# A change to a kernel

A Trainium2 kernel in Tile for eight cores. Each change is traced through the code before it is run; then its result is given, and at the end why.

## The inputs

From the reference program:

~~~python
kernel_name = 'mk_prb_d1_jaxref_r8_989fe9'
_drawn_inputs = setup_float32
def setup_float32(seed: int=0):
    np.random.seed(seed)
    _w = jnp.asarray
    def _L0_attn_setup():
        import jax, jax.numpy as jnp
        import numpy as np
        H = 16
        TOPK_RATIO = 0.05
        LN_EPS = 1e-05
        def _layernorm(t, gamma, beta):
            mu = t.mean(-1, keepdims=True)
            var = t.var(-1, keepdims=True)
            return (t - mu) * jax.lax.rsqrt(var + LN_EPS) * gamma + beta
        key = jax.random.key(0)
        ks = jax.random.split(key, 4)
        B, N, C = (2, 256, 128)
        x = jax.random.normal(ks[0], (B, N, C), dtype=jnp.float32)
        Wqkv = jax.random.normal(ks[1], (3 * C, C), dtype=jnp.float32) * (1.0 / np.sqrt(C))
        Wproj = jax.random.normal(ks[2], (C, C), dtype=jnp.float32) * (1.0 / np.sqrt(C))
        return {'x': x, 'Wqkv': Wqkv, 'bqkv': jnp.zeros((3 * C,), jnp.float32), 'q_gamma': jnp.ones((C // H,), jnp.float32), 'q_beta': jnp.zeros((C // H,), jnp.float32), 'k_gamma': jnp.ones((C // H,), jnp.float32), 'k_beta': jnp.zeros((C // H,), jnp.float32), 'alpha': jnp.full((H,), 0.5, jnp.float32), 'Wproj': Wproj, 'bproj': jnp.zeros((C,), jnp.float32)}
    _L0_attn_in = _L0_attn_setup()
    def _L0_ffn_setup():
        import jax, jax.numpy as jnp
        import numpy as np
        NUM_OPS, B, T, D = (8, 8, 64, 128)
        key = jax.random.key(0)
        k1, k2, k3, k4 = jax.random.split(key, 4)
        x = jax.random.normal(k1, (B, T, D), dtype=jnp.float32)
        W = jax.random.normal(k2, (NUM_OPS, D, D), dtype=jnp.float32) * 0.02
        b = jnp.zeros((NUM_OPS, D), dtype=jnp.float32)
        logits = 0.001 * jax.random.normal(k3, (NUM_OPS,), dtype=jnp.float32)
        u = jax.random.uniform(k4, (NUM_OPS,), dtype=jnp.float32, minval=1e-06, maxval=1.0 - 1e-06)
        return {'x': x, 'W': W, 'b': b, 'logits': logits, 'u': u}
    _L0_ffn_in = _L0_ffn_setup()
    _d = {'L0_attn_x': _L0_attn_in['x'], 'L0_attn_Wqkv': _L0_attn_in['Wqkv'], 'L0_attn_bqkv': _L0_attn_in['bqkv'], 'L0_attn_q_gamma': _L0_attn_in['q_gamma'], 'L0_attn_q_beta': _L0_attn_in['q_beta'], 'L0_attn_k_gamma': _L0_attn_in['k_gamma'], 'L0_attn_k_beta': _L0_attn_in['k_beta'], 'L0_attn_alpha': _L0_attn_in['alpha'], 'L0_attn_Wproj': _L0_attn_in['Wproj'], 'L0_attn_bproj': _L0_attn_in['bproj'], 'L0_ffn_W': _L0_ffn_in['W'], 'L0_ffn_b': _L0_ffn_in['b'], 'L0_ffn_logits': _L0_ffn_in['logits'], 'L0_ffn_u': _L0_ffn_in['u']}
    _x0 = _d['L0_attn_x']
    _d['L0_attn_x'] = jax.random.normal(jax.random.fold_in(jax.random.key(0), 1), (32, 256, 128), dtype=_x0.dtype)
    del _x0
    return _d
def setup_float32(seed=0):
    import zlib
    import numpy as np
    out = dict(_drawn_inputs(seed))
    spreads = {'L0_attn_bqkv': (0.0, 0.1),
     'L0_attn_q_gamma': (1.0, 0.2),
     'L0_attn_q_beta': (0.0, 0.1),
     'L0_attn_k_gamma': (1.0, 0.2),
     'L0_attn_k_beta': (0.0, 0.8),
     'L0_attn_alpha': (0.5, 0.6),
     'L0_attn_bproj': (0.0, 0.1),
     'L0_ffn_b': (0.0, 0.1)}
    factors = {}
    for name, (base, spread) in spreads.items():
        noise = np.random.default_rng([zlib.crc32(name.encode()), seed]).standard_normal(out[name].shape)
        drawn = base * np.exp(spread * noise) if base else spread * noise
        out[name] = jnp.asarray(drawn.astype(out[name].dtype))
    for name, factor in factors.items():
        out[name] = (out[name] * factor).astype(out[name].dtype)
    return out
def setup_inputs():
    return {k: jnp.asarray(v).astype(jnp.bfloat16) for k, v in setup_float32(0).items()}
~~~

## The kernel

This version passes the check below.

~~~python
import numpy as np
import ml_dtypes
import concourse.bass as bass
from concourse import mybir
F32, F16, BF16, F32R, U16 = mybir.dt.float32, mybir.dt.float16, mybir.dt.bfloat16, mybir.dt.float32r, mybir.dt.uint16
ALU = mybir.AluOpType
AF = mybir.ActivationFunctionType
AX = mybir.AxisListType
NB = 4
SCALE = 1.0 / float(np.sqrt(8.0))
EPS = 1e-5
def input_shard_spec():
    return {"L0_attn_x": (("core_a", "core_b", "hbm"), None, None)}
def kernel(tc, ins, outs):
    nc = tc.nc
    V, A, G, T, S = nc.vector, nc.scalar, nc.gpsimd, nc.tensor, nc.sync
    x, out = ins["L0_attn_x"], outs[0]
    blk = (np.arange(128)[:, None] // 8 == np.arange(128)[None, :] // 8).astype(np.float32)
    eye = np.eye(128, dtype=np.float32)
    sel = np.zeros((128, 4, 128), np.float32)
    for g in range(4):
        for j in range(4):
            for d in range(8):
                sel[32 * g + 8 * j + d, j, 32 * g + d] = 1.0
    selq = sel.copy()
    for g in range(4):
        selq[:, :, 32 * g + 16:32 * g + 24] = sel[:, :, 32 * g:32 * g + 8]
    coefs = np.repeat(np.array([-0.5, -0.5, -0.5, -0.5, 2.0 ** -14, 16.0], np.float16)[:, None], 1024, 1)
    c16 = nc.inline_tensor(np.concatenate([eye, eye - blk / 8, blk], 1).astype(np.float16), name="c16")
    cs16 = nc.inline_tensor(np.stack([sel, selq], 1).reshape(128, 1024).astype(np.float16), name="cs16")
    nexp = np.kron(np.eye(32, dtype=np.float32), -np.ones((1, 8), np.float32))
    nexp = np.kron(np.eye(2, dtype=np.float32), nexp)
    cn16 = nc.inline_tensor(np.concatenate([nexp, 0 * nexp]).astype(np.float16), name="cn16")
    ck16 = nc.inline_tensor(coefs, name="ck16")
    with (
        tc.sbuf_pool(name="const", bufs=1) as cp,
        tc.sbuf_pool(name="batch", bufs=2) as bp,
        tc.sbuf_pool(name="work", bufs=4) as wp,
        tc.psum_pool(name="ps", bufs=1) as pp,
        tc.tile_pool(name="dram", bufs=1, space=bass.MemoryType.DRAM) as dp,
    ):
        xts = [cp.tile([128, 2, 128], BF16, name=f"xt{b}") for b in range(NB)]
        S.dma_start(out=xts[0][:], in_=x[0].rearrange("(p t) c -> p t c", t=2))
        wq = cp.tile([128, 3, 128], BF16, name="wq")
        A.dma_start(out=wq[:], in_=ins["L0_attn_Wqkv"].rearrange("(s o) c -> o s c", s=3))
        k16 = cp.tile([128, 3, 128], F16, name="k16")
        S.dma_start(out=k16[:], in_=c16[:, :].rearrange("p (a b) -> p a b", a=3))
        ident, cmat, bmask = k16[:, 0, :], k16[:, 1, :], k16[:, 2, :]
        A.preload_act_table_set("natural_log_exp_and_others")
        rw = cp.tile([1, 640], BF16, name="rw")
        off, o = {}, 0
        for nm in ("L0_attn_bqkv", "L0_attn_q_gamma", "L0_attn_k_gamma", "L0_attn_q_beta", "L0_attn_k_beta",
                   "L0_attn_alpha", "L0_ffn_logits", "L0_ffn_u"):
            n = ins[nm].shape[0]
            off[nm] = (o, n)
            o += n
        def row(nm, lo=0, n=None):
            a, m = off[nm]
            return rw[0:1, a + lo:a + lo + (m if n is None else n)]
        def load_row(eng, nm):
            eng.dma_start(out=row(nm), in_=ins[nm][:].unsqueeze(0))
        load_row(S, "L0_attn_bqkv")
        bavg = cp.tile([128, 128], F32R, name="bavg")
        for nm in ("L0_attn_k_gamma", "L0_attn_k_beta", "L0_attn_q_gamma", "L0_attn_q_beta"):
            load_row(S, nm)
        ksel = cp.tile([128, 2, 4, 128], F16, name="ksel")
        S.dma_start(out=ksel[:], in_=cs16[:, :].rearrange("p (a j c) -> p a j c", a=2, j=4))
        for b in range(1, NB):
            S.dma_start(out=xts[b][:], in_=x[b].rearrange("(p t) c -> p t c", t=2))
        wp_ = cp.tile([128, 128], BF16, name="wp_")
        S.dma_start(out=wp_[:], in_=ins["L0_attn_Wproj"][:, :])
        kexp = cp.tile([128, 512], F16, name="kexp")
        S.dma_start(out=kexp[:], in_=cn16[:, :])
        load_row(S, "L0_attn_alpha")
        for nm in ("L0_ffn_logits", "L0_ffn_u"):
            load_row(S, nm)
        fb = cp.tile([128, 128], BF16, name="fb")
        bvz = cp.tile([128, 128], BF16, name="bvz")
        bqr = cp.tile([128, 256], F16, name="bqr")
        mxz = [cp.tile([128, 128], F16, name=f"mxz{b}") for b in range(2)]
        for t_ in (fb, bvz, bqr, *mxz):
            V.memset(t_[:], 0.0)
        S.dma_start(out=bvz[0:1], in_=ins["L0_attn_bqkv"][256:384].unsqueeze(0))
        S.dma_start(out=fb[0:1], in_=ins["L0_attn_bproj"][:].unsqueeze(0))
        epst = cp.tile([128, 1], F32, name="epst")
        V.memset(epst[:], EPS)
        onec = cp.tile([128, 1], F32, name="onec")
        V.memset(onec[:], 1.0)
        e8 = cp.tile([128, 1], BF16, name="e8")
        V.memset(e8[:], 1e-8)
        ones = cp.tile([1, 256], BF16, name="ones")
        V.memset(ones[:], 1.0)
        onesf = cp.tile([128, 256], BF16, name="onesf")
        V.memset(onesf[:], 1.0)
        KP = cp.tile([128, 4, 256], F16, name="KP")
        QP = [cp.tile([128, 4, 256], F16, name=f"QP{b}") for b in range(2)]
        QTM = [cp.tile([128, 2, 4, 4, 32], F16, name=f"QTM{b}") for b in range(2)]
        VP = [cp.tile([128, 2, 16, 9], BF16, name=f"VP{b}") for b in range(NB)]
        KE = [[cp.tile([128, 4, 256], F16, name=f"KE{b}{g}") for g in range(4)] for b in range(2)]
        KT = [[cp.tile([128, 4, 256], F16, name=f"KT{b}{g}") for g in range(4)] for b in range(2)]
        KD = [[cp.tile([128, 4, 128], F16, name=f"KD{b}{g}") for g in range(4)] for b in range(2)]
        KN = cp.tile([128, 4, 128], F16, name="KN")
        B8 = [cp.tile([128, 2, 4, 9], F32, name=f"B8{b}") for b in range(3)]
        for t_ in B8:
            V.memset(t_[:], 3.0e38)
        idr = cp.tile([128, 2, 128], F32R, name="idr")
        def zero(t_):
            G.memset(t_[:].rearrange("p j n -> p (j n)").bitcast(F32), 0.0)
        def zero_set(b):
            G.memset(QTM[b][:], 0.0)
            if not b:
                G.memset(VP[b][:], 1.0)
            for t_ in KD[b]:
                zero(t_)
            yield
            for t_ in KE[b] + KT[b][0:2]:
                zero(t_)
            yield
            for t_ in KT[b][2:4]:
                zero(t_)
            if b:
                zero(QP[b])
                for k in (1, 2, 3):
                    G.memset(VP[k][:], 1.0)
        def set_rows(b, keys):
            for g in range(4):
                t_, (lo, n, i) = keys[b][g], (13, 1, 5) if keys is KE else (8, 5, 0)
                S.dma_start(out=t_[32 * g + lo:32 * g + lo + n], in_=ck16[i:i + n, :].rearrange("r (j n) -> r j n", j=4))
        for _ in zero_set(0):
            pass
        for keys in (KE, KT):
            set_rows(0, keys)
        zero1 = zero_set(1)
        next(zero1)
        wqk = cp.tile([128, 256], F16, name="wqk")
        bqk = cp.tile([128, 2], BF16, name="bqk")
        bqc = cp.tile([128, 2], F32, name="bqc")
        wv = cp.tile([128, 128], BF16, name="wv")
        gb = cp.tile([128, 4], F32, name="gb")
        pw = pp.tile([128, 512], F32, name="pw", tag="st", bufs=4)
        pc = pp.tile([128, 16], F32, name="pc", tag="st", bufs=4)
        rx = cp.tile([1, 4, 16, 8], BF16, name="rx")
        def first_consts():
            T.matmul(pw[:, 0:128], lhsT=wq[:, 0, :], rhs=cmat, start=True, stop=True)
            T.matmul(pw[:, 128:256], lhsT=wq[:, 1, :], rhs=cmat, start=True, stop=True)
            T.matmul(pw[:, 256:384], lhsT=wq[:, 2, :], rhs=ident, start=True, stop=True)
            for i in range(2):
                T.matmul(pc[:, i:i + 1], lhsT=row("L0_attn_bqkv", 128 * i, 128), rhs=ones[0:1, 0:1], start=True, stop=True)
            A.copy(out=wqk[:], in_=pw[:, 0:256])
            A.copy(out=bqk[:], in_=pc[:, 0:2])
        def more_consts():
            T.matmul(pc[:, 8:10], lhsT=cmat, rhs=bqk[:], start=True, stop=True)
            A.copy(out=bqc[:], in_=pc[:, 8:10])
            A.activation(bavg[:], bmask, AF.Copy, scale=0.125)
            V.tensor_copy(rx[:], row("L0_attn_q_gamma", 0, 32).rearrange("p (i d) -> p i d", i=4).unsqueeze(2).to_broadcast([1, 4, 16, 8]))
        def gain_consts():
            for i in range(4):
                T.matmul(pc[:, 2 + i:3 + i], lhsT=rx[0:1, i].rearrange("p a d -> p (a d)"), rhs=ones[0:1, 0:1], start=True, stop=True)
            V.tensor_copy(gb[:], pc[:, 2:6])
        def more_consts2():
            for i, c in enumerate((1.0, -1.0)):
                A.activation(idr[:, i, :], ident, AF.Copy, scale=c)
            A.copy(out=wv[:], in_=pw[:, 256:384])
            pb = pp.tile([1, 256], F32, name="pb", tag="sc", bufs=3)
            for i in range(2):
                T.matmul(pb[:, 128 * i:128 * i + 128], lhsT=bqk[:, i:i + 1], rhs=cmat, start=True, stop=True)
            A.copy(out=bqr[0:1], in_=pb[:])
        late = {}
        def late_consts():
            pw2 = pp.tile([128, 512], F32, name="ms", tag="st", bufs=4)
            T.matmul(pw2[:, 0:128], lhsT=wp_[:], rhs=ident, start=True, stop=True)
            wpt = cp.tile([128, 128], F32, name="wpt")
            A.copy(out=wpt[:], in_=pw2[:, 0:128])
            al = cp.tile([128, 6], F32, name="al")
            ax = cp.tile([1, 16, 8], BF16, name="ax")
            G.tensor_copy(ax[:], row("L0_attn_alpha").unsqueeze(2).to_broadcast([1, 16, 8]))
            yield 3
            pa = pp.tile([128, 32], F32, name="pa", tag="st", bufs=4)
            T.matmul(pa[:, 0:1], lhsT=ax[:].rearrange("p a d -> p (a d)"), rhs=ones[0:1, 0:1], start=True, stop=True)
            T.matmul(pa[:, 8:16], lhsT=ones[:, 0:128], rhs=row("L0_ffn_logits"), start=True, stop=True)
            T.matmul(pa[:, 16:24], lhsT=ones[:, 0:128], rhs=row("L0_ffn_u"), start=True, stop=True)
            lu = cp.tile([128, 2, 8], F32, name="lu")
            A.copy(out=lu[:].rearrange("p a b -> p (a b)"), in_=pa[:, 8:24])
            alb = cp.tile([128, 1], F32, name="alb")
            A.copy(out=alb[:], in_=pa[:, 0:1])
            yield 2
            A.activation(al[:, 0:1], alb[:], AF.Abs)
            A.activation(al[:, 2:3], alb[:], AF.Sign)
            A.activation(al[:, 1:2], al[:, 0:1], AF.Exp, scale=-1.0)
            lnu = cp.tile([128, 8], F32, name="lnu")
            A.activation(lnu[:], lu[:, 1, :], AF.Ln)
            yield 2
            lm = cp.tile([128, 8], F32, name="lm")
            V.max(out=lm[:], in_=lu[:, 0, :])
            yield 2
            A.activation(al[:, 3:4], al[:, 1:2], AF.Ln, bias=onec[:])
            A.activation(al[:, 3:4], al[:, 3:4], AF.Exp, scale=-1.0)
            el = cp.tile([128, 8], F32, name="el")
            A.activation(el[:], lu[:, 0, :], AF.Exp, bias=lm[:, 0:1], scale=-1.0)
            yield 2
            G.tensor_scalar(al[:, 3:4], al[:, 3:4], -0.5, al[:, 2:3], op0=ALU.add, op1=ALU.mult)
            G.tensor_scalar(al[:, 4:5], al[:, 3:4], 1.0, 0.5, op0=ALU.mult, op1=ALU.add)
            G.tensor_scalar(al[:, 5:6], al[:, 3:4], -1.0, 0.5, op0=ALU.mult, op1=ALU.add)
            for i, nm in ((4, "wpa"), (5, "wpn")):
                late[nm] = cp.tile([128, 128], BF16, name=nm)
                G.tensor_scalar(late[nm][:], wpt[:], al[:, i:i + 1], 1.0, op0=ALU.mult, op1=ALU.mult)
            sc = cp.tile([128, 8], F32, name="sc")
            G.tensor_tensor(sc[:], el[:], lnu[:], op=ALU.mult)
            yield 6
            sm = cp.tile([128, 8], F32, name="sm")
            V.max(out=sm[:], in_=sc[:])
            si = cp.tile([128, 8], mybir.dt.uint32, name="si")
            V.max_index(out=si[:], in_max=sm[:], in_values=sc[:])
            yield
            idx = S.value_load(si[0:1, 0:1], min_val=0, max_val=7)
            wf = cp.tile([128, 128], BF16, name="wf")
            S.dma_start(out=wf[:], in_=ins["L0_ffn_W"][bass.ds(idx, 1)].rearrange("o d e -> d (o e)"))
            S.dma_start(out=fb[1:2], in_=ins["L0_ffn_b"][bass.ds(idx, 1), :])
            late.update(wf=wf)
        st = {}
        every = [cp.tile([128, 8, 256], BF16, name=f"every{b}") for b in range(NB)]
        def fill_keys(b, dst):
            for g in range(4):
                st[b]["fill"](dst[b % 2][g], g, 0, 256, 512)
        def moments(b):
            mv = st.setdefault(b, {})["mv"] = cp.tile([128, 2, 2], F32, name=f"mv{b}")
            bs = bp.tile([128, 2, 6], F32, name="bs")
            for t in range(2):
                V.bn_stats(out=bs[:, t, :], in_=xts[b][:, t, :])
            for t in range(2):
                V.bn_aggr(out=mv[:, t, :], in_=bs[:, t, :])
        def prologue(b):
            s = st.setdefault(b, {})
            xt = xts[b]
            E0 = b == 0
            W = 1 if E0 else 2
            W1 = 1 if b == NB - 1 else 2
            W3 = 2 if b == NB - 1 else 3
            if "mv" not in s:
                moments(b)
            mv = s["mv"]
            yield W
            rs = bp.tile([128, 2], F32, name="rs")
            A.activation(rs[:], mv[:, :, 1], AF.Ln, bias=epst[:])
            A.activation(rs[:], rs[:], AF.Exp, scale=-0.5)
            yield W
            xn = bp.tile([128, 2, 128], F16, name="xn")
            if b == 1:
                nm = bp.tile([128, 2], F32, name="nm")
                A.activation(nm[:], mv[:, :, 0], AF.Copy, scale=-1.0)
                for t in range(2):
                    A.activation(nm[:, t:t + 1], nm[:, t:t + 1], AF.Copy, scale=rs[:, t:t + 1])
                for t in range(2):
                    A.activation(xn[:, t, :], xt[:, t, :], AF.Identity, bias=nm[:, t:t + 1], scale=rs[:, t:t + 1])
            for t in range(2) if b != 1 else ():
                (V if E0 else G).tensor_scalar(xn[:, t, :], xt[:, t, :], mv[:, t, 0:1], rs[:, t:t + 1], op0=ALU.subtract, op1=ALU.mult)
            yield W if b < 2 else 3
            pt = pp.tile([128, 2, 128], F16, name="pt", tag="st", bufs=4)
            xnT = s["xnT"] = bp.tile([128, 256], F16, name="xnT", bufs=4)
            for t in range(2):
                T.transpose(pt[:, t, :], xn[:, t, :], ident)
            A.copy(out=xnT[:], in_=pt[:])
            yield W
            q3 = bp.tile([128, 640], F16, name="q3")
            qk = q3[:, 0:512].rearrange("p (i n) -> p i n", i=2)
            def affine(eng, i):
                eng.tensor_scalar(qk[:, i, :], qn[:, i, :], gb[:, i:i + 1], gb[:, 2 + i:3 + i], op0=ALU.mult, op1=ALU.add)
            if E0:
                pqs, sqs, pvs, rqs, qns = {}, {}, {}, {}, {}
                for i in (1, 0):
                    pqs[i] = pp.tile([128, 256], F32, name="pq", tag="st", bufs=4)
                    T.matmul(pqs[i][:], lhsT=wqk[:, 128 * i:128 * i + 128], rhs=xnT[:], start=True, stop=True)
                for i in (1, 0):
                    sqs[i] = bp.tile([128, 256], F32R, name=f"sq{i}", bufs=1)
                    A.activation(sqs[i][:], pqs[i][:], AF.Square, bias=bqc[:, i:i + 1])
                yield W
                for i in (1, 0):
                    pvs[i] = pp.tile([128, 256], F32, name="pv", tag="sc", bufs=3)
                    T.matmul(pvs[i][:], lhsT=bavg[:], rhs=sqs[i][:], start=True, stop=True)
                for i in (1, 0):
                    rqs[i] = bp.tile([128, 256], F32, name=f"rq{i}", bufs=1)
                    A.activation(rqs[i][:], pvs[i][:], AF.Ln, bias=epst[:])
                    A.activation(rqs[i][:], rqs[i][:], AF.Exp, scale=-0.5)
                yield W
                for i in (1, 0):
                    qns[i] = bp.tile([128, 256], F32, name=f"qn{i}", bufs=1)
                    V.scalar_tensor_tensor(qns[i][:], pqs[i][:], bqc[:, i:i + 1], rqs[i][:], op0=ALU.add, op1=ALU.mult)
                    V.tensor_scalar(qk[:, i, :], qns[i][:], gb[:, i:i + 1], gb[:, 2 + i:3 + i], op0=ALU.mult, op1=ALU.add)
                yield W
            else:
                pq = pp.tile([128, 2, 256], F32, name="pq", tag="st", bufs=4)
                sq = bp.tile([128, 2, 256], F32R, name="sq", bufs=1)
                rq = bp.tile([128, 2, 256], F32, name="rq", bufs=1)
                qn = bp.tile([128, 2, 256], F32, name="qn", bufs=1)
                qc = bp.tile([128, 2, 256], F32, name="qc", bufs=1)
                for i in (1, 0):
                    T.matmul(pq[:, i, :], lhsT=wqk[:, 128 * i:128 * i + 128], rhs=xnT[:], start=True, stop=False)
                    T.matmul(pq[:, i, :], lhsT=bqr[:, 128 * i:128 * i + 128], rhs=onesf[:], start=False, stop=True)
                A.activation(sq[:], pq[:], AF.Square)
                A.copy(out=qc[:], in_=pq[:])
                yield W
                pv = pp.tile([128, 2, 256], F32, name="pv", tag="st", bufs=4)
                for i in (1, 0):
                    T.matmul(pv[:, i, :], lhsT=bavg[:], rhs=sq[:, i, :], start=True, stop=True)
                A.activation(rq[:], pv[:], AF.Ln, bias=epst[:])
                A.activation(rq[:], rq[:], AF.Exp, scale=-0.5)
                yield W
                for i in (1, 0):
                    G.tensor_tensor(qn[:, i, :], qc[:, i, :], rq[:, i, :], op=ALU.mult)
                    affine(G, i)
                    if i:
                        G.tensor_scalar(q3[:, 512:640], q3[:, 256:384], -1.0, 1.0, op0=ALU.mult, op1=ALU.mult)
                    yield 1
                yield W - 1
            def pad_out(i, j0, n, eng=A):
                pz = pp.tile([128, 2, 256], F32, name="pz", tag="st", bufs=4)
                for k in range(n):
                    T.matmul(pz[:, k, :], lhsT=ksel[:, 1 - i, j0 + k, :], rhs=qk[:, i, :], start=True, stop=True)
                dst = (KP if i else QP[0])[:, j0:j0 + n, :]
                if i:
                    A.copy(out=dst, in_=pz[:, 0:n, :])
                elif eng is V:
                    V.tensor_copy(dst, pz[:, 0:n, :])
                else:
                    A.copy(out=dst, in_=pz[:, 0:n, :])
            def negate(eng, j0, n):
                eng.tensor_scalar(KN[:, j0:j0 + n, :], KP[:, j0:j0 + n, 0:128], -1.0, 1.0, op0=ALU.mult, op1=ALU.mult)
            def spread(first):
                if first:
                    for g in range(4):
                        lo = 32 * g
                        S.dma_start(out=KD[0][g][lo:lo + 8], in_=KP[lo:lo + 8, :, 128:256])
                        S.dma_start(out=KD[0][g][lo + 16:lo + 24], in_=KN[lo:lo + 8])
                for g in range(4):
                    lo = 32 * g
                    S.dma_start(out=(KE if first else KT)[0][g][lo:lo + 8], in_=KP[lo:lo + 8])
            if E0:
                pad_out(1, 0, 1)
                moments(2)
                pad_out(0, 0, 1, V)
                moments(3)
                negate(G, 0, 1)
                yield W
                pad_out(1, 1, 1)
                pad_out(0, 1, 1)
                negate(G, 1, 1)
                yield W
                pad_out(1, 2, 2)
                negate(G, 2, 2)
                spread(True)
                yield W
                pad_out(0, 2, 2)
                spread(False)
            else:
                D = dp.tile([128, 640], F16, name=f"D{b}")
                S.dma_start(out=D[:], in_=q3[:])
                def fill(dst, g, lo, c0, c1):
                    S.dma_start(out=dst[32 * g + lo:32 * g + lo + 8],
                                in_=D[32 * g:32 * g + 32, c0:c1].rearrange("(j d) n -> d j n", j=4))
                for g in range(4):
                    fill(QP[b % 2], g, 0, 0, 256)
                    fill(QP[b % 2], g, 16, 0, 256)
                for g in range(4):
                    fill(KD[b % 2][g], g, 0, 384, 512)
                    fill(KD[b % 2][g], g, 16, 512, 640)
                s["fill"] = fill
                if b == 1:
                    yield 3
                    fill_keys(b, KE)
                    set_rows(b, KE)
                    yield 2
                    fill_keys(b, KT)
                    set_rows(b, KT)
                else:
                    yield 5 if b == 2 else 2
            yield W1
            ptk = pp.tile([128, 2, 2, 128], F16, name="ptk", tag="st", bufs=4)
            for t in range(2):
                for i in range(2):
                    T.transpose(ptk[:, t, i, :], qk[:, i, 128 * t:128 * t + 128], ident)
            qtm = QTM[b % 2]
            tks = bp.tile([128, 2, 2, 128], F16, name="tks")
            A.copy(out=tks[:], in_=ptk[:])
            yield W3
            for t in range(2):
                (A.copy if E0 else G.tensor_copy)(out=qtm[:, t, :, :, 0:8].rearrange("p j g d -> p g j d"),
                                                  in_=tks[:, t, 0, :].rearrange("p (g j d) -> p g j d", g=4, j=4))
            mx = mxz[b % 2]
            V.tensor_reduce(mx[:, 0:64], tks[:].rearrange("p t i (h d) -> p (t i h) d", d=8), axis=AX.X, op=ALU.max)
            yield W1
            pmx = pp.tile([128, 128], F16, name="pmx", tag="st", bufs=4)
            T.transpose(pmx[:], mx[:], ident)
            mxT = bp.tile([128, 128], F16, name="mxT")
            A.copy(out=mxT[:], in_=pmx[:])
            pvv = pp.tile([128, 2, 128], F32, name="pvv", tag="st", bufs=4)
            for t in range(2):
                T.matmul(pvv[:, t, :], lhsT=xnT[:, 128 * t:128 * t + 128], rhs=wv[:], start=True, stop=False)
                T.matmul(pvv[:, t, :], lhsT=onesf[:, 0:128], rhs=bvz[:], start=False, stop=True)
            vp = VP[b]
            s["vp"] = True
            A.copy(out=vp[:, :, :, 0:8], in_=pvv[:].rearrange("p t (h d) -> p t h d", d=8))
            yield 2
            pls = pp.tile([128, 2, 2, 128], F32, name="pls", tag="st", bufs=4)
            for t in range(2):
                T.matmul(pls[:, t].rearrange("p i c -> p (i c)"), lhsT=mxT[:], rhs=kexp[:, 256 * t:256 * t + 256], start=True, stop=False, skip_group_check=True)
                for i in range(2):
                    T.matmul(pls[:, t, i, :], lhsT=qk[:, i, 128 * t:128 * t + 128], rhs=ident, start=False, stop=True, skip_group_check=True)
            ex = bp.tile([128, 2, 2, 128], F16, name="ex")
            A.activation(ex[:], pls[:], AF.Exp)
            yield 2
            sk = bp.tile([128, 2, 16], F32, name="sk")
            h4 = bp.tile([128, 2, 16, 4], F32, name="h4", bufs=1)
            h2 = bp.tile([128, 2, 16, 2], F32, name="h2", bufs=1)
            exk = ex[:, :, 1, :].rearrange("p t (h d) -> p t h d", d=8)
            G.tensor_tensor(h4[:], exk[:, :, :, 0:4], exk[:, :, :, 4:8], op=ALU.add)
            G.tensor_tensor(h2[:], h4[:, :, :, 0:2], h4[:, :, :, 2:4], op=ALU.add)
            G.tensor_tensor(sk[:], h2[:, :, :, 0], h2[:, :, :, 1], op=ALU.add)
            pe = pp.tile([128, 2, 128], F16, name="pe", tag="st", bufs=4)
            for t in range(2):
                T.transpose(pe[:, t, :], ex[:, t, 0, :], ident)
            eqT = bp.tile([128, 256], F16, name="eqT")
            A.copy(out=eqT[:], in_=pe[:])
            yield W3
            A.activation(sk[:], sk[:], AF.Ln)
            A.activation(sk[:], sk[:], AF.Exp, scale=-1.0)
            yield W1
            kf = bp.tile([128, 2, 16, 8], F16, name="kf")
            for t in range(2):
                G.tensor_tensor(kf[:, t], ex[:, t, 1, :].rearrange("p (h d) -> p h d", d=8),
                                sk[:, t, :].unsqueeze(2).to_broadcast([128, 16, 8]), op=ALU.mult)
            yield W3
            pkv = pp.tile([128, 144], F32, name="pkv", tag="st", bufs=4)
            for t in range(2):
                T.matmul(pkv[:], lhsT=kf[:, t].rearrange("p h d -> p (h d)"), rhs=vp[:, t].rearrange("p h d -> p (h d)"), start=(t == 0), stop=(t == 1))
            kvs = bp.tile([128, 16, 9], F32, name="kvs")
            A.copy(out=kvs[:].rearrange("p h d -> p (h d)"), in_=pkv[:])
            yield W1
            kvb = bp.tile([128, 128], BF16, name="kvb")
            ks = bp.tile([128, 1], F32, name="ks")
            ksb = bp.tile([128, 128], F16, name="ksb")
            G.tensor_scalar(ks[:], kvs[:, 0, 8:9], 1.0, 1e-6, op0=ALU.mult, op1=ALU.add)
            G.tensor_tensor(kvb[:].rearrange("p (h d) -> p h d", d=8), kvs[:, :, 0:8], bmask.rearrange("p (h d) -> p h d", d=8), op=ALU.mult)
            G.tensor_scalar(ksb[:], bmask, ks[:], 1.0, op0=ALU.mult, op1=ALU.mult)
            yield W3
            pl = pp.tile([128, 2, 256], F32, name="pl", tag="st", bufs=4)
            T.matmul(pl[:, 0, :], lhsT=kvb[:], rhs=eqT[:], start=True, stop=True)
            T.matmul(pl[:, 1, :], lhsT=ksb[:], rhs=eqT[:], start=True, stop=True)
            rl = bp.tile([128, 256], F32, name="rl", bufs=1)
            A.activation(rl[:], pl[:, 1, :], AF.Ln)
            A.activation(rl[:], rl[:], AF.Exp, scale=-1.0)
            pls = bp.tile([128, 256], F32, name="pls", bufs=1)
            A.copy(out=pls[:], in_=pl[:, 0, :])
            yield 2
            ol = s["ol"] = bp.tile([128, 256], BF16, name="ol", bufs=3)
            G.tensor_tensor(ol[:], pls[:], rl[:], op=ALU.mult)
        U = {}
        NU = 4 * NB
        NH = 4 * NU
        def pairs(n):
            u, g = divmod(n, 4)
            if u == NU - 1:
                return [(g // 2, g % 2 * 2 + k) for k in range(2)]
            return [(0, g), (1, g)]
        def diff(n, cnt=2):
            if n < 8 and cnt == 2:
                diff(n, 1)
                diff(n + 1, 1)
                return
            pd = pp.tile([128, 2, 2, 128], F32, name="dd", tag="st", bufs=4)
            for k in range(cnt):
                u = (n + k) // 4
                b, j = divmod(u, 4)
                for h, (t, g) in enumerate(pairs(n + k)):
                    q, lo = QP[b % 2][:, j, 128 * t:128 * t + 128], 32 * g
                    if cnt == 1:
                        T.matmul(pd[:, k, h, :], lhsT=q[lo:lo + 8], rhs=KP[lo:lo + 8, j, 128:256], start=True, stop=False, skip_group_check=True)
                        T.matmul(pd[:, k, h, :], lhsT=q[lo:lo + 8], rhs=KN[lo:lo + 8, j, :], start=False, stop=True, skip_group_check=True)
                    else:
                        T.matmul(pd[:, k, h, :], lhsT=q, rhs=KD[b % 2][g][:, j, :], start=True, stop=True, skip_group_check=True)
            r = wp.tile([128, cnt, 2, 128], F32R, name=f"r{cnt}", bufs=4)
            A.activation(r[:], pd[:, 0:cnt], AF.Relu)
            for k in range(cnt):
                U["r", n + k] = r[:, k]
        def scores(n):
            u, g = divmod(n, 4)
            b, j = divmod(u, 4)
            if g == 0:
                U[u] = dict(m8=wp.tile([128, 2, 4, 16], F32, name="m8"), es={})
            ps = U[u]["ps", g] = pp.tile([128, 2, 256], F32, name="sc", tag="sc", bufs=3)
            for h, (t, g) in enumerate(pairs(n)):
                q, lo = QP[b % 2][:, j, 128 * t:128 * t + 128], 32 * g
                if u < 2:
                    T.matmul(ps[:, h, :], lhsT=q[lo:lo + 8], rhs=KP[lo:lo + 8, j, :], start=(h == 0), stop=(n < 2), skip_group_check=True)
                else:
                    T.matmul(ps[:, h, :], lhsT=q, rhs=KE[b % 2][g][:, j, :], start=(h == 0), stop=False, skip_group_check=True)
            r = U.pop(("r", n), None)
            for i in range(2 if r is not None else 0):
                T.matmul(ps[:, :, 128 * i:128 * i + 128], lhsT=idr[:, i, :], rhs=r, start=False, stop=True, skip_group_check=True)
        def topk(n, other=()):
            u, g = divmod(n, 4)
            ps, m8, b8 = U[u].pop(("ps", g)), U[u]["m8"], B8[u % 3]
            other = iter(other)
            full = n < 2
            w = 256 if full else 128
            s2 = wp.tile([128, 2, w], F32, name=f"s2{w}", bufs=2 if full else 4)
            if full:
                V.memset(b8[:, :, g, 1:9], -3.0e38)
            tg = list(enumerate(pairs(n)))
            for h, (t, g) in tg:
                V.max(out=m8[:, t, g, 0:8], in_=ps[:, h, 0:w])
                if n < NH - 1:
                    next(other, None)
            for h, (t, g) in tg:
                V.match_replace(out=s2[:, h, :], in_to_replace=m8[:, t, g, 0:8], in_values=ps[:, h, 0:w], imm_value=-3.0e38)
                next(other, None)
            for h, (t, g) in tg if not full else ():
                V.max(out=b8[:, t, g, 1:9], in_=ps[:, h, 128:256])
                next(other, None)
            for h, (t, g) in tg:
                V.max(out=m8[:, t, g, 8:16], in_=s2[:, h, :])
                next(other, None)
            for _ in other:
                pass
        def stats(u, t0=0, t1=2):
            b, j = divmod(u, 4)
            row_ = QTM[b % 2][:, t0:t1, j]
            n = 4 * (t1 - t0)
            m8, b8 = U[u]["m8"][:], B8[u % 3][:]
            mn = wp.tile([128, n, 2, 7], F32, name="mn")
            av = bass.AP(m8.tensor, m8.offset + 64 * t0 + 11, [list(m8.ap[0]), [16, n], [1, 2], [-1, 7]])
            bv = bass.AP(b8.tensor, b8.offset + 36 * t0, [list(b8.ap[0]), [9, n], [0, 2], [1, 7]])
            V.tensor_tensor(mn[:], av, bv, op=ALU.min)
            v1 = U[u]["m8"][:, t0:t1, :, 0]
            V.tensor_scalar(row_[:, :, :, 13], v1, -0.0625, None, op0=ALU.mult)
            yield
            vw = wp.tile([128, t1 - t0, 4, 2], F32, name="vw")
            V.tensor_reduce(vw[:].rearrange("p t g c -> p (t g) c"), mn[:], axis=AX.X, op=ALU.max)
            yield
            V.scalar_tensor_tensor(row_[:, :, :, 12], v1, 0.0625, row_[:, :, :, 13], op0=ALU.mult, op1=ALU.max)
            V.tensor_copy(row_[:, :, :, 8:10], vw[:])
            yield
            V.tensor_tensor(row_[:, :, :, 10:12], vw[:], row_[:, :, :, 8:10], op=ALU.subtract)
        def stats_t(u, t0=0, t1=2):
            b, j = divmod(u, 4)
            qtm = QTM[b % 2]
            n = t1 - t0
            pqa = pp.tile([128, n, 128], F16, name="pqa", tag="st", bufs=4)
            for t in range(t0, t1):
                T.transpose(pqa[:, t - t0, :], qtm[:, t, j].rearrange("p g r -> p (g r)"), ident)
            qa = U[u]["qa", t0] = wp.tile([128, 128 * n], F16, name=f"qa{n}", bufs=3 if n == 2 else 2)
            A.copy(out=qa[:], in_=pqa[:].rearrange("p t n -> p (t n)"))
        def keys_by_queries(n, dst, keys):
            u, g = divmod(n, 4)
            b, j = divmod(u, 4)
            for h, (t, g) in enumerate(pairs(n)):
                kp = keys[b % 2][g][:, j, :]
                if u == NU - 1:
                    for mh in range(2):
                        T.matmul(dst[:, h, 128 * mh:128 * mh + 128], lhsT=kp[:, 128 * mh:128 * mh + 128], rhs=U[u]["qa", t][:], start=True, stop=True)
                else:
                    T.matmul(dst[:, h, :], lhsT=kp[:, 128 * h:128 * h + 128], rhs=U[u]["qa", 0][:], start=True, stop=True)
        def wexp(n):
            u, g = divmod(n, 4)
            pE = pp.tile([128, 2, 256], F32, name="st", tag="st", bufs=4)
            keys_by_queries(n, pE, KE)
            e = wp.tile([128, 2, 256], F16, name="e", bufs=16)
            A.activation(e[:], pE[:], AF.Exp, scale=SCALE)
            U[u]["es"][g] = [e]
        def wsel_(n, on_dve, tag="st"):
            u, g = divmod(n, 4)
            pT = pp.tile([128, 2, 256], F32, name=tag, tag=tag, bufs=4 if tag == "st" else 3)
            keys_by_queries(n, pT, KT)
            em = wp.tile([128, 2, 256], F16, name="em", bufs=12)
            e = U[u]["es"][g][0]
            if on_dve is None:
                U[u]["es"][g].append(em)
                return lambda: V.scalar_tensor_tensor(em[:], pT[:], 0.0, e[:], op0=ALU.is_ge, op1=ALU.mult)
            elif on_dve:
                V.scalar_tensor_tensor(em[:], pT[:], 0.0, e[:], op0=ALU.is_ge, op1=ALU.mult)
            else:
                sg = wp.tile([128, 2, 256], U16, name="sg", bufs=6)
                A.activation(sg[:], pT[:], AF.Sign)
                G.tensor_tensor(em[:].bitcast(U16), e[:].bitcast(U16), sg[:], op=ALU.mult)
            U[u]["es"][g].append(em)
        def av_mm(n, passes=(0, 1)):
            u, g = divmod(n, 4)
            b, j = divmod(u, 4)
            assert "vp" in st[b]
            if "av" not in st[b]:
                st[b]["av"] = pp.tile([128, 2, 16, 9], F32, name="av", tag="av", bufs=1)
                st[b]["first"] = True
            av, es = st[b]["av"], U[u]["es"][g]
            for k in passes:
                for h, (t, gg) in enumerate(pairs(n)):
                    head = 4 * gg + j
                    for mh in range(2):
                        if u == NU - 1:
                            lhsT, tt = es[k][:, h, 128 * mh:128 * mh + 128], t
                        else:
                            lhsT, tt = es[k][:, mh, 128 * h:128 * h + 128], h
                        if n >= NH - 2:
                            if "last" not in st[b]:
                                st[b]["last"] = pp.tile([128, 4, 9], F32, name="avl", tag="st", bufs=4)
                                st[b]["first"] = True
                            at = st[b]["last"][:, gg, :]
                        else:
                            at = av[:, tt, head, :]
                        dst, rhs = (at, VP[b][:, mh, head, :]) if k else (at[:, 8:9], e8[:])
                        T.matmul(dst, lhsT=lhsT, rhs=rhs, start=st[b].pop("first", False), stop=k == 1 and mh == 1, skip_group_check=True)
        def epilogue(b, cc):
            s = st[b]
            tail = b == NB - 1
            pf = None
            def proj_pre():
                nonlocal pf
                pf = pp.tile([128, 2, 128], F32, name="pf", tag="st", bufs=4)
                for t in range(2):
                    T.matmul(pf[:, t, :], lhsT=s["xnT"][:, 128 * t:128 * t + 128], rhs=late["wf"][:], start=(t == 0), stop=False, skip_group_check=True)
                    T.matmul(pf[:, t, :], lhsT=ident, rhs=xts[b][:, t, :], start=False, stop=False, skip_group_check=True)
                    T.matmul(pf[:, t, :], lhsT=onesf[:, 0:128], rhs=fb[:], start=False, stop=b >= NB - 2, skip_group_check=True)
            def linear(dst, t, start):
                T.matmul(dst, lhsT=s["ol"][:, 128 * t:128 * t + 128], rhs=late["wpn"][:], start=start, stop=False, skip_group_check=True)
            def send(fin):
                sender(b, cc, fin)
            if b >= NB - 2:
                proj_pre()
                pre = bp.tile([128, 2, 128], F32, name="pre")
                A.copy(out=pre[:], in_=pf[:])
                yield
            av = s["av"]
            rd = bp.tile([128, 2, 16], F32, name="rd", bufs=1)
            o1 = bp.tile([128, 2, 16, 8], BF16, name="o1", bufs=1)
            oT = bp.tile([128, 2, 128], BF16, name="oT")
            fin = bp.tile([128, 2, 128], BF16, name="fin")
            def recip(t0, t1):
                A.activation(rd[:, t0:t1], av[:, t0:t1, :, 8], AF.Ln)
                A.activation(rd[:, t0:t1], rd[:, t0:t1], AF.Exp, scale=-1.0)
            def turn(po, t, dst):
                T.matmul(dst, lhsT=o1[:, t].rearrange("p h d -> p (h d)"), rhs=ident, start=True, stop=True, skip_group_check=True)
            if tail:
                avj, rdj, o1j = (x_.rearrange("p t (g j) d -> p t g j d", j=4) for x_ in (av[:], rd[:].unsqueeze(3), o1[:]))
                parts = ((0, slice(0, 4)), (1, slice(0, 3)))
                for t, js in parts:
                    r_ = rdj[:, t, :, js, 0]
                    A.activation(r_, avj[:, t, :, js, 8], AF.Ln)
                    A.activation(r_, r_, AF.Exp, scale=-1.0)
                yield
                avl = s["last"]
                pfs = [pp.tile([128, 128], F32, name="pf", tag="st", bufs=4) for _ in range(2)]
                for t in range(2):
                    linear(pfs[t][:], t, True)
                yield
                for t, js in parts:
                    V.tensor_tensor(o1j[:, t, :, js], avj[:, t, :, js, 0:8], rdj[:, t, :, js].to_broadcast([128, 4, js.stop, 8]), op=ALU.mult)
                V.reciprocal(rdj[:, 1, :, 3, 0], avl[:, :, 8])
                V.tensor_tensor(o1j[:, 1, :, 3], avl[:, :, 0:8], rdj[:, 1, :, 3].to_broadcast([128, 4, 8]), op=ALU.mult)
                for t in range(2):
                    po = pp.tile([128, 128], F32, name="po", tag="st", bufs=4)
                    turn(None, t, po[:])
                    A.copy(out=oT[:, t], in_=po[:])
                for t in range(2):
                    T.matmul(pfs[t][:], lhsT=oT[:, t], rhs=late["wpa"][:], start=False, stop=True, skip_group_check=True)
                    V.tensor_tensor(fin[:, t], pfs[t][:], pre[:, t], op=ALU.add)
                send(fin)
                return
            recip(0, 2)
            an = bp.tile([128, 2, 16, 8], F32, name="an", bufs=1)
            A.copy(out=an[:], in_=av[:, :, :, 0:8])
            yield
            G.tensor_tensor(o1[:], an[:], rd[:].unsqueeze(3).to_broadcast([128, 2, 16, 8]), op=ALU.mult)
            yield
            yield
            po = pp.tile([128, 2, 128], F32, name="po", tag="st", bufs=4)
            for t in range(2):
                turn(po, t, po[:, t])
            A.copy(out=oT[:], in_=po[:])
            yield
            if b == NB - 2:
                pf = pp.tile([128, 2, 128], F32, name="pf", tag="st", bufs=4)
            else:
                proj_pre()
            for t in range(2):
                linear(pf[:, t, :], t, b == NB - 2 and t == 0)
                T.matmul(pf[:, t, :], lhsT=oT[:, t], rhs=late["wpa"][:], start=False, stop=True, skip_group_check=True)
            if b == NB - 2:
                yield
                V.tensor_tensor(fin[:], pf[:], pre[:], op=ALU.add)
            else:
                A.copy(out=fin[:], in_=pf[:])
            send(fin)
        def sender(b, cc, fin):
            cc.remote_dma_broadcast_einops(every[b][:], fin[:].rearrange("p t c -> p (t c)"), remote_sem=cc.sems[b], repeat="R p f -> S p R f")
            cc.wait_inc(cc.sems[b], 16, acquire=[every[b][:]])
            S.dma_start(out=out.rearrange("(r b) (p t) c -> b p r (t c)", b=NB, t=2)[b], in_=every[b][:])
        LU = NU - 1
        e_at, t_at, a_at = {}, {}, {}
        for n in range(4 * LU - 8):
            e_at.setdefault(n + (7 if n < 40 else 6 if n < 48 else 5), []).append(n)
            t_at.setdefault(n + (9 if n < 40 else 7 if n < 48 else 6), []).append(n)
        for n in range(4 * LU - 12):
            a_at.setdefault(max(n + (12 if n < 40 else 10 if n < 48 else 9), 16 * (n // 16) + 14), []).append(n)
        for tab, rows in (
            (e_at, ((57, (52,)), (58, (53, 54)), (59, (55,)), (61, (56, 57, 58, 59)))),
            (t_at, ((58, (52,)), (59, (53, 54)), (60, (55,)), (61, (56,)))),
            (a_at, ((60, (48, 49)), (61, (50, 51)), (62, (52, 53)))),
        ):
            for k, what in rows:
                tab.setdefault(k, []).extend(what)
        with (
            tc.manual_schedule(),
            tc.collective(replica_groups=[list(range(8))], shared_outs=[e[:] for e in every], sems=NB) as cc,
        ):
            pro0, pro1 = prologue(0), prologue(1)
            for k in range(9):
                next(pro0)
                if k == 1:
                    first_consts()
                if k == 3:
                    more_consts()
                    next(pro1)
                if k == 5:
                    gain_consts()
                if k == 7:
                    scores(0)
                    more_consts2()
                    next(zero1)
                    next(pro1)
                if k == 8:
                    scores(1)
                    next(zero1, None)
                    diff(2)
            diff(4)
            due = {}
            gens = [[pro0, 0], [pro1, 0]]
            for i in range(NH):
                u, g = divmod(i, 4)
                if i + 2 < NH:
                    scores(i + 2)
                for b in (2, 3):
                    if i == 16 * b - 27:
                        gens.append([prologue(b), i])
                if i in (23, 39):
                    fill_keys(i // 16 + 1, KE)
                if i in (26, 42):
                    fill_keys(i // 16 + 1, KT)
                if i in (28, 44):
                    gens.append([epilogue(i // 16 - 1, cc), i])
                if i == 50:
                    epi2 = epilogue(2, cc)
                if i in (50, 58, 59, 60, 61, 62):
                    next(epi2, None)
                if i == 8:
                    gens.append([late_consts(), i])
                if i % 2 and i + 6 < NH:
                    diff(i + 5)
                for item in list(gens):
                    if item[1] == i:
                        try:
                            step = next(item[0]) or 1
                            item[1] = i + (1 if item[0] is pro1 and i < 8 else step)
                        except StopIteration:
                            gens.remove(item)
                if g == 0 and u:
                    topk(i, stats(u - 1))
                elif u == LU and g == 2:
                    topk(i, stats(u, 0, 1))
                else:
                    topk(i)
                for f in due.pop(i, []):
                    f()
                if i == 52:
                    epi = epilogue(NB - 1, cc)
                    next(epi)
                for n in e_at.get(i, []):
                    wexp(n)
                for n in t_at.get(i, []):
                    if i % 16 == 2 and i > 16:
                        due.setdefault(i + 2, []).append(wsel_(n, None))
                    else:
                        wsel_(n, False)
                for a in a_at.get(i, []):
                    av_mm(a)
                if u == LU:
                    if g == 0:
                        stats_t(u - 1)
                    elif g == 2:
                        stats_t(u, 0, 1)
                        wsel_(4 * LU - 3, False, "sc")
                    elif g == 3:
                        for n in range(56, 60):
                            av_mm(n, (0,))
                        wexp(4 * LU)
                        wexp(4 * LU + 1)
                        av_mm(54)
                        av_mm(55)
                elif g == (0 if u > 12 else 1 if u > 10 else 2) and u:
                    stats_t(u - 1)
            for gen, _ in gens:
                for _ in gen:
                    pass
            n0 = 4 * LU
            for _ in stats(LU, 1, 2):
                pass
            for _ in epi2:
                pass
            wsel_(n0, True)
            stats_t(LU, 1, 2)
            wsel_(n0 - 2, False, "sc")
            wsel_(n0 + 1, True)
            wexp(n0 + 2)
            wexp(n0 + 3)
            wsel_(n0 - 1, True, "sc")
            wsel_(n0 + 2, True, "sc")
            av_mm(56, (1,))
            for n in (60, 61):
                av_mm(n, (0,))
            wsel_(n0 + 3, True, "sc")
            for n in (57, 60, 61, 59, 58):
                av_mm(n, (1,))
            next(epi)
            for n in (n0 + 2, n0 + 3):
                av_mm(n, (0,))
            next(epi)
            for n in (n0 + 2, n0 + 3):
                av_mm(n, (1,))
            for _ in epi:
                pass
~~~

## The check

Each version is built for the chip and then run in the instruction-level simulator with its race detector on. The run must end, and the outputs must be finite and agree with the reference within bounds. A version can fail by a data race, a semaphore race, a deadlock, NaN or inf, wrong values, a read of memory that it has not written, or a refusal by the build. The simulator fills memory that was never written with NaN and refuses most reads of bytes that still belong to an earlier tile. Tile gives a tile its slot at its first write; tiles of one tag take their slots in the order in which the code first writes them, while other ready work may be reordered; a deadlock over slots is found when the kernel is built.

## Change 1, to the kernel above

~~~diff
--- before.py
+++ after.py
@@ -737,11 +737,11 @@
                 if i + 2 < NH:
                     scores(i + 2)
                 for b in (2, 3):
-                    if i == 16 * b - 27:
+                    if i == (9 if b == 2 else 21):
                         gens.append([prologue(b), i])
-                if i in (23, 39):
+                if i in (26, 39):
                     fill_keys(i // 16 + 1, KE)
-                if i in (26, 42):
+                if i in (28, 42):
                     fill_keys(i // 16 + 1, KT)
                 if i in (28, 44):
                     gens.append([epilogue(i // 16 - 1, cc), i])
@@ -774,7 +774,7 @@
                 for n in e_at.get(i, []):
                     wexp(n)
                 for n in t_at.get(i, []):
-                    if i % 16 == 2 and i > 16:
+                    if i == 18:
                         due.setdefault(i + 2, []).append(wsel_(n, None))
                     else:
                         wsel_(n, False)
~~~

### Trace

1. Hunks, in order.
 - Hunk 1a: `prologue(2)` starts at i=9, where `16 * b - 27` gave 5. `prologue(3)` stays at 21. Every tile of batch 2's prologue moves by 4 trips: `bp` tags, `st` PSUM slots, QP[0], KD[0], QTM[0], VP[2], `mxz[0]` and the DRAM tile `D`.
 - Hunk 1b: `fill_keys(2, KE)` moves from 23 to 26, and `fill_keys(2, KT)` from 26 to 28. 39 and 42 stay.
 - Hunk 2: the delayed DVE form of `wsel_` stays only at i=18. Trips 34 and 50 now take `wsel_(n, False)`, which uses `sg` and a GpSimd multiply.

2. Resume trips of `prologue(2)` (W=2, W1=2, W3=3): 9 start, 11 `rs`, 13 `xn`, 16 `pt`, 18 `pq`, 20 `pv`/`rq`, 22 and 23 `qn`, 24 empty, 25 `D` and fills. `yield 5` gives 30, and `yield W1` gives 32 for `ptk`. Then 35 `qtm`, 37 `pvv`, 39 `pls`, 41 `sk`/`h4`, 44 Ln, 46 `kf`, 49 `pkv`, 51 `kvb`, 54 `pl`/`rl`, 56 `ol`.

3. Is `st[2]["fill"]` set before `fill_keys`? `s["fill"] = fill` runs at 25 and the call is at 26; 26//16+1 = 2 and 28//16+1 = 2. Old readers of KE[0] end with `wexp(15)` at 22, and of KT[0] with `wsel_(15)` at 24. New readers are `scores(32)` at 30 and `wsel_(32)` at 41. Closed by `if i in (26, 39):`.

4. Are QP[0] and KD[0] filled before the first difference of batch 2? `diff(i + 5)` reaches n=32 at i=27, after the fills at 25. The old reader `scores(15)` is at 13. Closed.

5. QTM[0] columns 0:8 are written at 35. `stats(8)` runs at 36 and `stats_t(8)` at 38. The old reader `stats_t(3)` is at 18. VP[2] is written at 37, and `av_mm(32)` comes at max(44, 46) = 46, so `assert "vp" in st[b]` holds. `epi2` reads `s["ol"]` in its step at 62, after 56. These close.

6. Hunk 2: at 34 n=25 goes through `sg` (bufs=6) and G instead of `due`; `em` is still appended before `av_mm` at 37 or later. At 50 the map n+7 gives 43 and n+6 gives none (n=44 has n+7=51). GpSimd touches only SBUF operands here, and `sg` is written by ScalarE from PSUM. Legal.

7. Do batches 2 and 3 now overlap inside a tag with one slot? `prologue(3)` (W1=1, W3=2) runs: 21, 23, 25, 28 `pt`, 30 `sq`, 32 `rq`, 34, 35, 36, 37 fills, 39, 40 `ptk`, 42, 43, 45, 47 `h4`, 49, 50 `kf`, 52 `pkv`, 53 `kvb`, 55 `pl`/`rl`, 57 `ol`.
 - `sq`, `rq`, `qn`, `qc`: batch 2 is finished at 25, batch 3 starts at 30. Fine.
 - `h4`, `h2`: 41 against 47. Fine.
 - `rl` and the SBUF `pls`, both `bufs=1`: batch 2 writes at 54 and reads in `G.tensor_tensor(ol[:], pls[:], rl[:], op=ALU.mult)` at 56. Batch 3 executes `A.activation(rl[:], pl[:, 1, :], AF.Ln)` at 55, between the two. Before the change batch 2 wrote at 50 and read at 52, so the slot was free by 55.

8. Can the wait at 55 be met? Batch 3's `rl` takes the only slot at its first write, so it needs the release after batch 2's multiply, issued on GpSimd at 56. ScalarE stops there. Later in trip 55 `t_at` holds n=49 (49+6), so `wsel_(49, False)` issues `A.activation(sg[:], pT[:], AF.Sign)` behind the stopped Ln, and `G.tensor_tensor(em...)` needs that `sg`. This GpSimd multiply precedes the `ol` multiply on GpSimd's queue. The Trainium skill's PSUM page states that the ScalarE and GpSimdE queues are strict FIFO. The cycle is: Ln of batch 3 on A, `ol` of batch 2 on G, `em` of 49 on G, Sign of 49 on A, Ln of batch 3.

9. Could reordering open the cycle? The region is under `tc.manual_schedule()`, whose body is not printed; read as keeping the written order, the cycle is fixed at build time. Only a scheduler that lifts the `ol` multiply ahead of trip 55 would escape.

10. Weighing: the key, query and value buffers keep their order, and no unwritten read or illegal operand was found. The single-slot `rl`/`pls` pair is requested again before its last reader is issued, with in-order queues closing the loop. The forecast is a deadlock over slots, found by the build.

Verdict before the run: it deadlocks (chance of passing: 6 in 100).

### Result

The version deadlocked.

~~~text
concourse.bass_interp.DeadlockException: Deadlock detected!
Tile rl_3095 (needed by I-3096, InstActivation from kernel.py::449) is waiting for a slot of tag 'rl' (without tag= or offset=, a tile's tag is its name) of pool 'batch' (bufs=1); all of that tag's slots are held by rl_3039.
Tile st_3158 (needed by I-3159, InstMatmult from kernel.py::561) is waiting for a slot of tag 'st' (without tag= or offset=, a tile's tag is its name) of pool 'ps' (bufs=4); all of that tag's slots are held by pl_3092, st_3109, st_3114, st_3153.
If the tiles on a line above must be live at the same time, raise bufs= for their tag or give some of them another tag.
Core 0, ins I-3097, InstActivation from kernel.py::450 deadlocked waiting for instruction I-3096, InstActivation from kernel.py::449 to complete in instruction I-3097
Core 0, ins I-3099, InstTensorCopy from kernel.py::452 deadlocked waiting for instruction I-3097, InstActivation from kernel.py::450 to start in instruction I-3099
Core 0, ins I-3099, InstTensorCopy from kernel.py::452 deadlocked waiting for instruction I-3096, InstActivation from kernel.py::449 to start in instruction I-3099
Core 0, ins I-3113, InstActivation from kernel.py::567 deadlocked waiting for instruction I-3099, InstTensorCopy from kernel.py::452 to start in instruction I-3113
Core 0, ins I-3119, InstActivation from kernel.py::582 deadlocked waiting for instruction I-3113, InstActivation from kernel.py::567 to start in instruction I-3119
Core 0, ins I-3120, InstTensorTensor from kernel.py::583 deadlocked waiting for instruction I-3119, InstActivation from kernel.py::582 to complete in instruction I-3120
Core 0, ins I-3135, InstTensorTensor from kernel.py::455 deadlocked waiting for instruction I-3120, InstTensorTensor from kernel.py::583 to start in instruction I-3135
Core 0, ins I-3157, InstActivation from kernel.py::567 deadlocked waiting for instruction I-3113, InstActivation from kernel.py::567 to start in instruction I-3157
[cut]
~~~

## Trying a fix

Steps 7 and 8 found this: rl_3095 is batch 3's Ln (I-3096), rl_3039 batch 2's reciprocal. I-3119/I-3120 are the Sign and multiply ahead of the `ol` multiply, I-3135. Repair needs a second slot for `rl`, and for SBUF `pls`, copied by I-3099 before that same reader.

~~~diff
--- before.py
+++ after.py
@@ -446,8 +446,8 @@
             T.matmul(pl[:, 0, :], lhsT=kvb[:], rhs=eqT[:], start=True, stop=True)
             T.matmul(pl[:, 1, :], lhsT=ksb[:], rhs=eqT[:], start=True, stop=True)
-            rl = bp.tile([128, 256], F32, name="rl", bufs=1)
+            rl = bp.tile([128, 256], F32, name="rl", bufs=2)
             A.activation(rl[:], pl[:, 1, :], AF.Ln)
             A.activation(rl[:], rl[:], AF.Exp, scale=-1.0)
-            pls = bp.tile([128, 256], F32, name="pls", bufs=1)
+            pls = bp.tile([128, 256], F32, name="pls", bufs=2)
             A.copy(out=pls[:], in_=pl[:, 0, :])
             yield 2
~~~

Batch 1's last use is at trip 36, so batches 2 and 3 get one slot each and the Ln at 55 no longer needs the multiply at 56. The `st` slots then drain through ScalarE. Cost: 2 KiB per partition, with the printed tiles at roughly 180 to 190 KiB. `eqT`, `kvb` and `ex` have two slots, and `h4` is read before 47. The remaining risk is a hidden PSUM ordering fault; passing is likely. Chance of passing: 90 in 100.

The patched version was refused by the build.

~~~text
(TensorTensor: I-727)Source Kernel "test_kernel:timed_kernel"File "kernel.py",line 583 [ERROR] [NCC_EBIR039] Integer operation mult with dtype uint16 not supported on Pool engine - This operation/dtype combination is not supported on Pool engine. Bitwise ops (and, or, xor, not) are only supported on DVE for 32-bit integers. abs_value_int is a unary op and not valid for TensorTensor.
~~~

### A second try, on top of the first

The run reports no deadlock now: the first fault no longer shows, and a refusal does. The message names line 583, `G.tensor_tensor(em[:].bitcast(U16), e[:].bitcast(U16), sg[:], op=ALU.mult)`, as I-727: a uint16 `mult`, which the build does not support on Pool. The line stands in `wsel_(n, False)` before the change, which only adds calls at trips 34 and 50; `t_at` reaches it first at 9. `sg` is written from -1, 0 or 1, so the product relies on -1 becoming 0 in uint16 and on 1 leaving the bits of `e`. The repair has to supply a floating-point mask of 0 or 1 on the same engines: Sign into F16, Relu for -1, then an F16 product. Moving the multiply to VectorE would undo hunk 2's purpose. No other printed Pool arithmetic is integer.

~~~diff
--- before.py
+++ after.py
@@ -579,7 +579,8 @@
                 V.scalar_tensor_tensor(em[:], pT[:], 0.0, e[:], op0=ALU.is_ge, op1=ALU.mult)
             else:
-                sg = wp.tile([128, 2, 256], U16, name="sg", bufs=6)
+                sg = wp.tile([128, 2, 256], F16, name="sg", bufs=6)
                 A.activation(sg[:], pT[:], AF.Sign)
-                G.tensor_tensor(em[:].bitcast(U16), e[:].bitcast(U16), sg[:], op=ALU.mult)
+                A.activation(sg[:], sg[:], AF.Relu)
+                G.tensor_tensor(em[:], e[:], sg[:], op=ALU.mult)
             U[u]["es"][g].append(em)
         def av_mm(n, passes=(0, 1)):
~~~

F16 operands remove the integer operation, and the mask stays 1 for a positive score, 0 otherwise. `sg` keeps its size and six slots; Relu only follows Sign on ScalarE, so no new slot cycle appears. An infinite `e` times 0 would give NaN, but `e` carries the subtracted row maximum, and the VectorE form multiplies by 0 too. Left over: another refusal that the single printed error hid, or the bounds. Chance of passing: 83 in 100.

The patched version passed the check.

The run confirms that both patches together pass; the patched version was not run on a chip. The second slots of `rl` and `pls` remove the cycle and keep all three moves of the change. It costs 2 KiB per partition for `rl` and `pls`, plus one ScalarE Relu per `wsel_(n, False)`. The slot for `pls` was not tested alone. The first kernel holds the refused uint16 line and is given as passing; no run explains that difference.

## Why change 1 failed

Deciding rule: a `bufs=1` tag has one slot (code and message), taken at first write (given with the check). Under `tc.manual_schedule()`, instructions on one engine issue in order (message). Before the change batch 2 read `rl` at 52, ahead of batch 3's write at 55, and that gap protected the lines.

The second fault is another rule, which the build's refusal states: Pool does not support `mult` with dtype uint16. It concerns operand types, not order, and the deadlock came before it. The change did not write that line.

On a chip. The build stops while the instructions are being ordered, so no program exists and nothing reaches a chip.

The trace in hindsight. Steps 7 and 8 decided the deadlock: trips 54, 55 and 56 recount correctly, and the cycle matches the message. Step 8 leaves out ScalarE instructions between the Ln and the Sign; the cycle closes without naming them.

The "only" of step 9 is false, and the forecast does not rest on it: a scheduler that put the Sign of 49 ahead of batch 3's Ln would open the cycle as well. The body of `tc.manual_schedule()` is not printed; the result settles that no reordering rescued this build.

Step 6 calls the `sg` route "Legal." after looking at memory spaces alone. The first try's build refused its uint16 product on Pool, and the patched version passes with an F16 mask. That `pls` would block by itself is not run.

To carry over. When one of two software-pipelined generators is started later, recompute for both the trips of first write and last read of every tag they share whose live tiles could outnumber its slots, every `bufs=1` tag included, using each one's own step widths. If a first write needs a slot before the last read of the tile that holds it, follow the in-order queues from that waiting write to see whether the reader sits behind it. Before calling an instruction legal, check its operation and dtype on that engine as well as its memory spaces.
